# A change to a kernel

A Trainium2 kernel in raw Bass. Each change is traced through the code before it is run; then its result is given, and at the end why.

## The inputs

From the reference program:

~~~python
kernel_name = 'mk_gnn_resnorm_d1_gnn_r8_14d9f1'
_drawn_inputs = setup_inputs
def setup_inputs(seed: int=0):
    np.random.seed(seed)
    _w = jnp.asarray
    def _rec_inputs():
        import jax
        import jax.numpy as jnp
        _gk = jax.random.key(seed)
        x = -0.0006008 + 1.001 * jax.random.normal(jax.random.fold_in(_gk, 1), (6250, 256), jnp.float32)
        src = jax.random.randint(jax.random.fold_in(_gk, 2), (100000,), 0, 6250, jnp.int32)
        dst = jax.random.randint(jax.random.fold_in(_gk, 3), (100000,), 0, 6250, jnp.int32)
        _o = jnp.argsort(dst, stable=True)
        src = src[_o]
        dst = dst[_o]
        return (x, src, dst)
    x, src, dst = _rec_inputs()
    def _L0_gnn_setup():
        import jax, jax.numpy as jnp
        import numpy as np
        N_NODES = 1250
        N_EDGES = 40000
        D = 256
        key = jax.random.key(seed)
        k1, k2, k3, k4, k5 = jax.random.split(key, 5)
        x = jax.random.normal(k1, (N_NODES, D), dtype=jnp.float32)
        src = jax.random.randint(k2, (N_EDGES,), 0, N_NODES, dtype=jnp.int32)
        dst = jax.random.randint(k3, (N_EDGES,), 0, N_NODES, dtype=jnp.int32)
        s = 1.0 / np.sqrt(D)
        theta_w = jax.random.uniform(k4, (D, D), jnp.float32, -s, s)
        theta_b = jnp.zeros((D,), jnp.float32)
        phi_w = jax.random.uniform(k5, (D, D), jnp.float32, -s, s)
        phi_b = jnp.zeros((D,), jnp.float32)
        return {'x': x, 'src': src, 'dst': dst, 'theta_w': theta_w, 'theta_b': theta_b, 'phi_w': phi_w, 'phi_b': phi_b}
    _L0_gnn_all = _L0_gnn_setup()
    _L0_gnn_in = {k: v for k, v in _L0_gnn_all.items() if k in ('theta_w', 'theta_b', 'phi_w', 'phi_b')}
    del _L0_gnn_all
    return {'x': x, 'src': src, 'dst': dst, 'L0_gnn_theta_w': _L0_gnn_in['theta_w'], 'L0_gnn_theta_b': _L0_gnn_in['theta_b'], 'L0_gnn_phi_w': _L0_gnn_in['phi_w'], 'L0_gnn_phi_b': _L0_gnn_in['phi_b']}
def setup_inputs(seed=0):
    import zlib
    import numpy as np
    out = dict(_drawn_inputs(seed))
    spreads = {'L0_gnn_theta_b': (0.0, 0.1), 'L0_gnn_phi_b': (0.0, 0.1)}
    factors = {}
    for name, (base, spread) in spreads.items():
        noise = np.random.default_rng([zlib.crc32(name.encode()), seed]).standard_normal(out[name].shape)
        drawn = base * np.exp(spread * noise) if base else spread * noise
        out[name] = jnp.asarray(drawn.astype(out[name].dtype))
    for name, factor in factors.items():
        out[name] = (out[name] * factor).astype(out[name].dtype)
    return out
~~~

## The kernel

This version passes the check below.

~~~python
from contextlib import ExitStack
import concourse.bass as bass
from concourse import mybir
P = 128
ALU = mybir.AluOpType
ACT = mybir.ActivationFunctionType
F32 = mybir.dt.float32
BF16 = mybir.dt.bfloat16
I32 = mybir.dt.int32
AX_X = mybir.AxisListType.X
FLT_MAX = 3.4028234663852886e38
EPS = 1e-5
CHUNK = 7
PARTS = (4, 3)
GROUP = 3
HELD = 6
EARLY = 51
def build(nc, x, xt, src, dst, theta_t, phi_t, theta_b, phi_b, out):
    N, D = x.shape
    NT = (N + P - 1) // P
    KC = D // P
    STEPS = src.shape[1]
    CHUNKS = NT // CHUNK
    SLOTS = HELD * GROUP
    HALF = 2 * D
    EMPTY = P * STEPS
    FAR = 1 << 20
    LAST_ROWS = N - (NT - 1) * P
    assert NT % CHUNK == 0 and CHUNKS % 2 == 1 and D % P == 0 and sum(PARTS) == CHUNK
    assert HALF < STEPS <= 2 * HALF and NT * P <= 1 << 13 and 2 * CHUNK <= SLOTS
    START = list(range(0, STEPS, GROUP))
    STOP = [min(k + GROUP, STEPS) for k in START]
    NG = len(START)
    EARLY_GROUPS = [6 + 2 * e for e in range(EARLY)]
    EARLY_OF = {START[g]: e for e, g in enumerate(EARLY_GROUPS)}
    CONVERT_AT = {2 * e: e for e in range(EARLY)}
    MARK_AT = {4 + 4 * t: t for t in range(NT)}
    EDGES_AT, ENDS_AT = 4 + 4 * NT, 8 + 4 * NT
    A_AT = {204 + t: t for t in range(NT)}
    X_TILES = 4
    X_AT = {112 + 8 * i: i for i in range((NT - 1) // X_TILES)}
    EMPTIED = EARLY_GROUPS[-1] + 1
    assert (NT - 1) % X_TILES == 0 and EMPTIED < min(X_AT) and max(X_AT) < NG
    assert ENDS_AT < NG and max(A_AT) < NG and CONVERT_AT.keys() <= set(range(NG))
    GATHERED = [k for k in range(STEPS) if k not in EARLY_OF]
    PLACE = {k: i % SLOTS for i, k in enumerate(GATHERED)}
    LANDED = 8
    ARRIVED, arrived = [], [0] * LANDED
    for g in range(NG):
        arrived[g % LANDED] += 16 * sum(k in PLACE for k in range(START[g], STOP[g]) if k != STEPS - 1)
        ARRIVED.append(arrived[g % LANDED])
    TAIL = [(NT - 1, 1, SLOTS - 2)]
    TAIL += [(4 * i, 4, 4 * (i % 4)) for i in range((NT - 1) // 4 - 1)]
    TAIL += [(NT - 5, 2, 12), (NT - 3, 1, 14), (NT - 2, 1, 15)]
    LAST_USER = []
    for j, (_, n, slot) in enumerate(TAIL):
        LAST_USER.append(max((i for i in range(j) if TAIL[i][2] < slot + n and slot < TAIL[i][2] + TAIL[i][1]),
                             default=None))
    NORMALISED = [sum(n for _, n, _ in TAIL[:j + 1]) for j in range(len(TAIL))]
    with ExitStack() as ctx:
        def sb(name, shape, dt=F32):
            return ctx.enter_context(nc.sbuf_tensor(name, shape, dt))
        def ps(name, shape):
            return ctx.enter_context(nc.psum_tensor(name, shape, F32))
        def sem(name):
            return ctx.enter_context(nc.semaphore(name))
        b_table = nc.dram_tensor("b_table", (NT * P, D), F32).ap()
        runmax = nc.dram_tensor("runmax", (P * STEPS + 1, D), F32).ap()
        runmax_by_p = runmax[0:P * STEPS].rearrange("(p k) d -> p k d", p=P)
        xt_sb = sb("xt_sb", [P, 2 * CHUNK, KC, P])
        theta_sb = sb("theta_sb", [P, KC, D])
        diff_sb = sb("diff_sb", [P, KC, D])
        bias = sb("bias", [P, D])
        bias2 = sb("bias2", [P, D])
        early = sb("early", [P, max(EARLY, NT), D])
        x_sb = early[:, 0:NT, :]
        a_sb = sb("a_sb", [P, NT, D])
        rows = sb("rows", [P, SLOTS, D])
        hist = sb("hist", [P, SLOTS, D])
        idx = sb("idx", [P, STEPS], I32)
        reset = sb("reset", [P, STEPS])
        none = sb("none", [P, D])
        hi = sb("hi", [P, STEPS], BF16)
        lo = sb("lo", [P, STEPS], BF16)
        signs = sb("signs", [P, STEPS], BF16)
        reached = sb("reached", [P, P], BF16)
        row_of = sb("row_of", [P, P], BF16)
        p_col = sb("p_col", [P, 1], BF16)
        first_node = sb("first_node", [P, NT])
        last_node = sb("last_node", [P, NT])
        node_up = sb("node_up", [P, NT])
        in_row = sb("in_row", [P, NT])
        edges = sb("edges", [P, NT + 1])
        end = sb("end", [P, NT])
        has = sb("has", [P, NT])
        move_down = sb("move_down", [P, P])
        to_first = sb("to_first", [P, P])
        conv_t = sb("conv_t", [P, KC, P])
        cols_i = sb("cols_i", [P, P], I32)
        part_i = sb("part_i", [P, 1], I32)
        cols = sb("cols", [P, P])
        cols_b = sb("cols_b", [P, P], BF16)
        part = sb("part", [P, 1])
        ident = sb("ident", [P, P])
        ones = sb("ones", [P, P])
        small = sb("small", [P, 16])
        fix_row = sb("fix_row", [P, 1], I32)
        diag = sb("diag", [P, P])
        carry_on = sb("carry_on", [P, P])
        scanned = sb("scanned", [P, KC, P + 1])
        fix = sb("fix", [P, D])
        end_row = sb("end_row", [P, NT], I32)
        stats = sb("stats", [P, SLOTS, 6])
        meanvar = sb("meanvar", [P, SLOTS, 2])
        sd = sb("sd", [P, SLOTS])
        eps = sb("eps", [P, 1])
        rstd = sb("rstd", [P, SLOTS])
        shift = sb("shift", [P, SLOTS])
        hist_flat = hist[:].rearrange("p u d -> p (u d)")
        dwin = hist_flat[:, 0:STEPS + 2].bitcast(I32)
        flag = hist_flat[:, 1000:1000 + STEPS]
        pos = hist_flat[:, 2000:2000 + STEPS]
        pos_i = hist_flat[:, 3000:3000 + STEPS].bitcast(I32)
        assert STEPS + 2 <= 1000 and (SLOTS - 1) * D >= 3000 + STEPS
        acc = ps("acc", [P, 4, D])
        ps_t = ps("ps_t", [P, 2, D])
        ps_b = ps("ps_b", [P, 2, D])
        ps_a = [ps("ps_a0", [P, 2, D]), ps("ps_a1", [P, 2, D])]
        ps_d = ps("ps_d", [P, 4, D])
        dst_rows = ps_d[:].rearrange("p j d -> p (j d)")
        rows_of_nodes = dst_rows[:, 4 * D - NT:4 * D]
        assert STEPS <= 4 * D - NT
        b_psum = [acc[:, 0, :], acc[:, 2, :], ps_t[:, 0, :], ps_b[:, 0, :], ps_a[0][:, 0, :], ps_a[1][:, 0, :],
                  ps_d[:, 0, :]]
        assert len(b_psum) == CHUNK
        s_w = sem("weights_loaded")
        s_xt = [[sem(f"xt_chunk_loaded{h}_{part}") for part in range(2)] for h in range(2)]
        s_idx = sem("src_loaded")
        s_dst = sem("dst_loaded")
        s_bias = sem("bias_loaded")
        s_iota = sem("iotas_made")
        s_diff = sem("diff_made")
        s_bmm = sem("b_tile_in_psum")
        s_bev = sem("b_tile_evacuated")
        s_bout = [sem(f"b_chunk_written{h}") for h in range(2)]
        s_prep = sem("prep_steps")
        s_const = sem("constants_ready")
        s_flags = sem("flags_spread")
        s_none = sem("empty_row_made")
        s_noneout = sem("empty_row_written")
        s_xrows = sem("x_rows_gathered")
        s_ct = sem("rows_transposed")
        s_cte = sem("transposed_rows_copied")
        s_cb = sem("rows_converted")
        s_cbe = sem("converted_rows_copied")
        s_got = [sem(f"rows_gathered{i}") for i in range(LANDED)]
        s_got_end = sem("last_row_gathered")
        s_fold = sem("steps_folded")
        s_copied = sem("groups_copied")
        s_hout = [sem(f"maxima_written{i}") for i in range(HELD)]
        s_reached = sem("reached_rows_marked")
        s_rowof = sem("rows_of_nodes_marked")
        s_dstrow = sem("dst_rows_of_nodes_in_psum")
        s_inrow = sem("edges_compared_in_row")
        s_edges = sem("edges_up_to_nodes")
        s_former = sem("edges_up_to_former_nodes")
        s_ends = sem("last_edges_ready")
        s_at = [sem(f"xt_tile_loaded{i}") for i in range(2 * CHUNK)]
        s_amm = sem("a_tile_in_psum")
        s_aev = sem("a_tile_evacuated")
        s_pad = sem("short_tile_cleared")
        s_x = sem("x_loaded")
        s_lastt = sem("last_maxima_transposed")
        s_scan = sem("partitions_scanned")
        s_carry = sem("carries_by_partition")
        s_fixin = sem("fix_rows_gathered")
        s_fixed = sem("fix_rows_ready")
        s_fixout = sem("fix_rows_written")
        s_max = [sem(f"node_maxima_gathered{j}") for j in range(len(TAIL))]
        s_taken = sem("node_maxima_added")
        s_o = sem("output_steps")
        s_var = sem("variances_ready")
        s_sd = sem("deviations_ready")
        s_scale = sem("scales_ready")
        s_norm = sem("tiles_normalised")
        s_out = [sem(f"output_written{j}") for j in range(len(TAIL))]
        block = ctx.enter_context(nc.Block())
        @block.sync
        def _(sp):
            by_chunk = xt.rearrange("(c j) p k n -> c p j (k n)", j=CHUNK)
            xt_flat = xt_sb[:].rearrange("p j k n -> p j (k n)")
            table = b_table.rearrange("(c j p) d -> c p j d", j=CHUNK, p=P)
            def load(c, part):
                h = c % 2
                at = slice(PARTS[0] * part, PARTS[0] + PARTS[1] * part)
                sp.dma_start(xt_flat[:, h * CHUNK + at.start:h * CHUNK + at.stop],
                             by_chunk[c][:, at]).then_inc(s_xt[h][part], 16)
            sp.dma_start(idx[:], src).then_inc(s_idx, 16)
            sp.dma_start(theta_sb[:], theta_t.rearrange("(c p) d -> p c d", p=P)).then_inc(s_w, 16)
            sp.dma_start(diff_sb[:], phi_t.rearrange("(c p) d -> p c d", p=P)).then_inc(s_w, 16)
            for c in range(2):
                for part in range(2):
                    load(c, part)
            for c in range(CHUNKS):
                h = c % 2
                if c + 2 < CHUNKS:
                    sp.wait_ge(s_bmm, c * CHUNK + PARTS[0])
                    load(c + 2, 0)
                    sp.wait_ge(s_bmm, (c + 1) * CHUNK)
                    load(c + 2, 1)
                sp.wait_ge(s_bev, (c + 1) * CHUNK)
                sp.dma_start(table[c], rows[:, h * CHUNK:(h + 1) * CHUNK, :]).then_inc(s_bout[h], 16)
            sp.wait_ge(s_none, 1)
            sp.dma_start(runmax[EMPTY:EMPTY + 1, :], none[0:1, :]).then_inc(s_noneout, 16)
            by_load = x[0:(NT - 1) * P].rearrange("(c t p) d -> c p t d", p=P, t=X_TILES)
            def load_tile(t):
                if t >= 2 * CHUNK:
                    sp.wait_ge(s_amm, t - 2 * CHUNK + 1)
                sp.dma_start(xt_flat[:, t % (2 * CHUNK)],
                             xt[t].rearrange("p k n -> p (k n)")).then_inc(s_at[t % (2 * CHUNK)], 16)
            sp.wait_ge(s_bmm, NT)
            for t in range(2 * CHUNK):
                load_tile(t)
            for g in range(NG):
                n, slot = STOP[g] - START[g], g % HELD * GROUP
                sp.wait_ge(s_copied, g + 1)
                sp.dma_start(runmax_by_p[:, START[g]:STOP[g], :],
                             hist[:, slot:slot + n, :]).then_inc(s_hout[g % HELD], 16)
                if g == EMPTIED:
                    sp.wait_ge(s_pad, 1)
                    sp.dma_start(x_sb[0:LAST_ROWS, NT - 1, :], x[(NT - 1) * P:N]).then_inc(s_x, 16)
                if g in X_AT:
                    i = X_AT[g]
                    sp.dma_start(x_sb[:, i * X_TILES:(i + 1) * X_TILES, :], by_load[i]).then_inc(s_x, 16)
                if g in A_AT and A_AT[g] + 2 * CHUNK - 2 < NT and A_AT[g] >= 2:
                    load_tile(A_AT[g] + 2 * CHUNK - 2)
            out_tiles = out[0:(NT - 1) * P].rearrange("(t p) d -> p t d", p=P)
            for j, (t, n, slot) in enumerate(TAIL):
                sp.wait_ge(s_norm, NORMALISED[j])
                if t == NT - 1:
                    sp.dma_start(out[t * P:N], hist[0:LAST_ROWS, slot, :]).then_inc(s_out[j], 16)
                else:
                    sp.dma_start(out_tiles[:, t:t + n, :], hist[:, slot:slot + n, :]).then_inc(s_out[j], 16)
            for j in range(len(TAIL)):
                sp.wait_ge(s_out[j], 16)
        @block.gpsimd
        def _(pool):
            nc.gpsimd.iota(cols_i[:], pattern=[[1, P]], base=0, channel_multiplier=0).then_inc(s_iota, 1)
            nc.gpsimd.iota(part_i[:], pattern=[[1, 1]], base=0, channel_multiplier=1).then_inc(s_iota, 1)
            nc.gpsimd.iota(pos_i, pattern=[[1, STEPS]], base=0, channel_multiplier=0).then_inc(s_iota, 1)
            pool.wait_ge(s_idx, 16)
            for k, e in EARLY_OF.items():
                pool.indirect_dma_start(
                    out=early[:, e, :], out_offset=None, in_=x,
                    in_offset=bass.IndirectOffsetOnAxis(ap=idx[:, k:k + 1], axis=0)
                ).then_inc(s_xrows, 16)
            pool.wait_ge(s_bout[0], 16 * (CHUNKS + 1) // 2)
            pool.wait_ge(s_bout[1], 16 * (CHUNKS // 2))
            for g in range(NG):
                these = [k for k in range(START[g], STOP[g]) if k in PLACE]
                last = GATHERED.index(these[-1])
                if last >= SLOTS:
                    pool.wait_ge(s_fold, GATHERED[last - SLOTS] + 1)
                for k in these:
                    pool.indirect_dma_start(
                        out=rows[:, PLACE[k], :], out_offset=None, in_=b_table,
                        in_offset=bass.IndirectOffsetOnAxis(ap=idx[:, k:k + 1], axis=0)
                    ).then_inc(s_got[g % LANDED] if k < STEPS - 1 else s_got_end, 16)
            for i in range(HELD):
                pool.wait_ge(s_hout[i], 16 * len(range(i, NG, HELD)))
            pool.wait_ge(s_ends, 1)
            pool.wait_ge(s_noneout, 16)
            pool.indirect_dma_start(
                out=fix[:], out_offset=None, in_=runmax,
                in_offset=bass.IndirectOffsetOnAxis(ap=fix_row[:], axis=0),
                bounds_check=P * STEPS - 1, oob_is_err=False).then_inc(s_fixin, 16)
            pool.wait_ge(s_fixed, 1)
            pool.indirect_dma_start(
                out=runmax, out_offset=bass.IndirectOffsetOnAxis(ap=fix_row[:], axis=0), in_=fix[:],
                in_offset=None, bounds_check=P * STEPS - 1, oob_is_err=False).then_inc(s_fixout, 16)
            pool.wait_ge(s_fixout, 16)
            for j, (t, n, slot) in enumerate(TAIL):
                if LAST_USER[j] is not None:
                    pool.wait_ge(s_taken, LAST_USER[j] + 1)
                for i in range(n):
                    pool.indirect_dma_start(
                        out=rows[:, slot + i, :], out_offset=None, in_=runmax,
                        in_offset=bass.IndirectOffsetOnAxis(ap=end_row[:, t + i:t + i + 1], axis=0)
                    ).then_inc(s_max[j], 16)
        @block.scalar
        def _(act):
            act.dma_start(dwin, dst).then_inc(s_dst, 16)
            act.dma_start(bias[:], theta_b.rearrange("(a d) -> a d", a=1).broadcast_to([P, D])).then_inc(s_bias, 16)
            act.dma_start(bias2[:], phi_b.rearrange("(a d) -> a d", a=1).broadcast_to([P, D])).then_inc(s_bias, 16)
            for t in range(NT):
                c, j = divmod(t, CHUNK)
                if j == 0 and c >= 2:
                    act.wait_ge(s_bout[c % 2], 16 * (c // 2))
                act.wait_ge(s_bmm, t + 1)
                nc.scalar.copy(rows[:, c % 2 * CHUNK + j, :], b_psum[j]).then_inc(s_bev, 1)
            act.wait_ge(s_const, 1)
            act.wait_ge(s_xrows, 16 * EARLY)
            for g in range(NG):
                if g in CONVERT_AT:
                    e = CONVERT_AT[g]
                    if e:
                        act.wait_ge(s_cb, e)
                        nc.scalar.copy(early[:, e - 1, :], ps_b[:, 0, :]).then_inc(s_cbe, 1)
                    act.wait_ge(s_ct, e + 1)
                    nc.scalar.copy(conv_t[:].rearrange("p k n -> p (k n)"), ps_t[:, 0, :]).then_inc(s_cte, 1)
                if g == 2 * EARLY:
                    act.wait_ge(s_cb, EARLY)
                    nc.scalar.copy(early[:, EARLY - 1, :], ps_b[:, 0, :]).then_inc(s_cbe, 1)
                n, slot, at = STOP[g] - START[g], g % HELD * GROUP, g % 2 * 2
                act.wait_ge(s_fold, STOP[g])
                if g >= HELD:
                    act.wait_ge(s_hout[g % HELD], 16 * (g // HELD))
                nc.scalar.copy(hist[:, slot:slot + n - 1, :], acc[:, at:at + n - 1, :]).then_inc(s_copied, 1)
                if g in MARK_AT:
                    t = MARK_AT[g]
                    act.wait_ge(s_dstrow, t + 1)
                    nc.scalar.activation(signs[:], dst_rows[:, 0:STEPS], ACT.Sign, bias=node_up[:, t:t + 1],
                                         scale=-1.0, accum_out=in_row[:, t:t + 1]).then_inc(s_inrow, 1)
            for i in range(HELD):
                act.wait_ge(s_hout[i], 16 * len(range(i, NG, HELD)))
            for j, (_, n, slot) in enumerate(TAIL):
                these = slice(slot, slot + n)
                act.wait_ge(s_var, j + 1)
                nc.scalar.activation(sd[:, these], meanvar[:, these, 1], ACT.Sqrt,
                                     bias=eps[:, 0:1]).then_inc(s_sd, 1)
                act.wait_ge(s_scale, j + 1)
                for i in range(slot, slot + n):
                    nc.scalar.activation(hist[:, i, :], hist[:, i, :], ACT.Identity, scale=rstd[:, i:i + 1],
                                         bias=shift[:, i:i + 1]).then_inc(s_norm, 1)
        @block.tensor
        def _(pe):
            pe.wait_ge(s_diff, 1)
            for t in range(NT):
                c, j = divmod(t, CHUNK)
                h = c % 2
                if j in (0, PARTS[0]):
                    pe.wait_ge(s_xt[h][j > 0], 16 * (c // 2 + 1))
                if c:
                    pe.wait_ge(s_bev, t - CHUNK + 1)
                for k in range(KC):
                    mm = pe.matmul(b_psum[j], xt_sb[:, h * CHUNK + j, k, :], diff_sb[:, k, :],
                                   start=(k == 0), stop=(k == KC - 1))
                mm.then_inc(s_bmm, 1)
            pe.wait_ge(s_bev, NT)
            pe.wait_ge(s_const, 1)
            pe.matmul(ps_b[:, 0, 0:P], ones[:], diag[:], start=True, stop=True).then_inc(s_flags, 1)
            pe.wait_ge(s_const, 2)
            pe.wait_ge(s_xrows, 16 * EARLY)
            def product(e):
                pe.wait_ge(s_cte, e + 1)
                if e:
                    pe.wait_ge(s_cbe, e)
                for k in range(KC):
                    mm = pe.matmul(ps_b[:, 0, :], conv_t[:, k, :], diff_sb[:, k, :],
                                   start=(k == 0), stop=(k == KC - 1))
                mm.then_inc(s_cb, 1)
            for g in range(NG):
                if g in CONVERT_AT:
                    e = CONVERT_AT[g]
                    if e:
                        product(e - 1)
                    for k in range(KC):
                        mm = pe.transpose(ps_t[:, 0, k * P:(k + 1) * P], early[:, e, k * P:(k + 1) * P], ident[:])
                    mm.then_inc(s_ct, 1)
                if g == 2 * EARLY:
                    product(EARLY - 1)
                if g in MARK_AT:
                    t = MARK_AT[g]
                    pe.wait_ge(s_rowof, t + 1)
                    if t:
                        pe.wait_ge(s_inrow, t)
                    for at, n in ((0, HALF), (HALF, STEPS - HALF)):
                        pe.matmul(dst_rows[:, at:at + n], row_of[:], hi[:, at:at + n], start=True, stop=False)
                        pe.matmul(dst_rows[:, at:at + n], row_of[:], lo[:, at:at + n], start=False, stop=True)
                    pe.matmul(rows_of_nodes[:, t:t + 1], row_of[:], p_col[:], start=True,
                              stop=True).then_inc(s_dstrow, 1)
                if g == EDGES_AT:
                    pe.wait_ge(s_edges, 1)
                    pe.matmul(ps_d[:, 0, 0:NT], move_down[:], edges[:, 1:NT + 1], start=True, stop=False)
                    pe.matmul(ps_d[:, 0, 0:NT], to_first[:], edges[:, 0:NT], start=False,
                              stop=True).then_inc(s_former, 1)
                if g in A_AT:
                    t = A_AT[g]
                    pe.wait_ge(s_at[t % (2 * CHUNK)], 16 * (t // (2 * CHUNK) + 1))
                    if t >= 2:
                        pe.wait_ge(s_aev, t - 1)
                    for k in range(KC):
                        mm = pe.matmul(ps_a[t % 2][:, 0, :], xt_sb[:, t % (2 * CHUNK), k, :], theta_sb[:, k, :],
                                       start=(k == 0), stop=(k == KC - 1))
                    mm.then_inc(s_amm, 1)
            pe.wait_ge(s_cbe, EARLY)
            pe.wait_ge(s_fold, STEPS)
            end_slot = (NG - 1) % HELD * GROUP + STOP[-1] - START[-1] - 1
            for k in range(KC):
                mm = pe.transpose(ps_t[:, 0, k * P:(k + 1) * P], hist[:, end_slot, k * P:(k + 1) * P], ident[:])
            mm.then_inc(s_lastt, 1)
            pe.wait_ge(s_scan, KC)
            for k in range(KC):
                mm = pe.transpose(ps_b[:, 0, k * P:(k + 1) * P], scanned[:, k, 0:P], ident[:])
            mm.then_inc(s_carry, 1)
        @block.vector
        def _(dve):
            prep = [0]
            def then(ins):
                prep[0] += 1
                ins.then_inc(s_prep, 1)
                dve.wait_ge(s_prep, prep[0])
            dve.wait_ge(s_w, 32)
            nc.vector.tensor_tensor(diff_sb[:], diff_sb[:], theta_sb[:], ALU.subtract).then_inc(s_diff, 1)
            dve.wait_ge(s_iota, 3)
            nc.vector.tensor_copy(cols[:], cols_i[:])
            nc.vector.tensor_copy(cols_b[:], cols_i[:])
            nc.vector.tensor_copy(pos, pos_i)
            then(nc.vector.tensor_copy(part[:], part_i[:]))
            nc.vector.tensor_scalar(ident[:], cols[:], part[:, 0:1], None, ALU.is_equal)
            then(nc.vector.tensor_scalar(small[:, 6:7], part[:], 1.0, None, ALU.add))
            nc.vector.tensor_scalar(move_down[:], cols[:], small[:, 6:7], None, ALU.is_equal)
            then(nc.vector.tensor_scalar(small[:, 10:11], part[:], float(P - 1), None, ALU.is_equal))
            nc.vector.tensor_scalar(to_first[:], cols[:], 0.0, small[:, 10:11], ALU.is_equal, ALU.mult)
            nc.vector.tensor_copy(p_col[:], part[:])
            then(nc.vector.tensor_scalar(small[:, 11:12], part[:], 0.5, None, ALU.add))
            nc.vector.tensor_scalar(node_up[:], cols[:, 0:NT], float(P), small[:, 11:12], ALU.mult, ALU.add)
            nc.vector.memset(edges[:, 0:1], 0.0)
            nc.vector.memset(ones[:], 1.0)
            nc.vector.memset(fix[:], 0.0)
            nc.vector.memset(eps[:], EPS)
            nc.vector.memset(scanned[:, :, 0:1], 0.0)
            nc.vector.memset(none[:], -FLT_MAX).then_inc(s_none, 1)
            dve.wait_ge(s_dst, 16)
            cur, before, after = dwin[:, 1:STEPS + 1], dwin[:, 0:STEPS], dwin[:, 2:STEPS + 2]
            then(nc.vector.tensor_tensor(flag, cur, before, ALU.not_equal))
            nc.vector.tensor_copy(small[:, 0:1], flag[:, 0:1])
            nc.vector.tensor_scalar(reset[:], flag, -2.0, 1.0, ALU.mult, ALU.add)
            then(nc.vector.tensor_reduce(small[:, 1:2], flag, AX_X, ALU.max))
            nc.vector.tensor_scalar(reset[:], reset[:], FLT_MAX, None, ALU.mult)
            then(nc.vector.tensor_tensor(flag, cur, after, ALU.not_equal))
            then(nc.vector.scalar_tensor_tensor(flag, flag, -4096.0, pos, ALU.mult, ALU.add))
            then(nc.vector.tensor_reduce(small[:, 2:3], flag, AX_X, ALU.min))
            then(nc.vector.scalar_tensor_tensor(small[:, 3:4], small[:, 2:3], 0.0, small[:, 0:1],
                                                ALU.is_ge, ALU.add))
            then(nc.vector.tensor_scalar(small[:, 3:4], small[:, 3:4], float(FAR), 4096.0, ALU.mult, ALU.add))
            then(nc.vector.scalar_tensor_tensor(small[:, 4:5], part[:], float(STEPS), small[:, 3:4],
                                                ALU.mult, ALU.add))
            then(nc.vector.tensor_tensor(small[:, 5:6], small[:, 4:5], small[:, 2:3], ALU.add))
            nc.vector.tensor_copy(fix_row[:], small[:, 5:6])
            then(nc.vector.tensor_scalar(pos_i, cur, ~127, None, ALU.bitwise_and))
            nc.vector.tensor_copy(hi[:], pos_i)
            nc.vector.tensor_copy(small[:, 7:8], dwin[:, 0:1])
            then(nc.vector.tensor_copy(small[:, 9:10], dwin[:, STEPS:STEPS + 1]))
            nc.vector.tensor_scalar(first_node[:], cols[:, 0:NT], float(-P), small[:, 7:8], ALU.mult, ALU.add)
            nc.vector.tensor_scalar(last_node[:], cols[:, 0:NT], float(-P), small[:, 9:10], ALU.mult, ALU.add)
            then(nc.vector.tensor_scalar(pos.bitcast(I32), cur, 127, None, ALU.bitwise_and))
            nc.vector.tensor_copy(lo[:], pos.bitcast(I32))
            then(nc.vector.tensor_scalar(diag[:], ident[:], small[:, 1:2], None, ALU.mult))
            dve.wait_ge(s_bias, 32)
            nc.vector.tensor_tensor(bias[:], bias[:], bias2[:], ALU.add).then_inc(s_const, 1)
            dve.wait_ge(s_const, 1)
            dve.wait_ge(s_flags, 1)
            then(nc.vector.tensor_scalar(carry_on[:], ps_b[:, 0, 0:P], -2.0, 1.0, ALU.mult, ALU.add))
            nc.vector.tensor_scalar(carry_on[:], carry_on[:], FLT_MAX, None, ALU.mult).then_inc(s_const, 1)
            dve.wait_ge(s_none, 1)
            def row_at(k):
                return rows[:, PLACE[k], :] if k in PLACE else early[:, EARLY_OF[k], :]
            former = none[:]
            for g in range(NG):
                n, slot, at = STOP[g] - START[g], g % HELD * GROUP, g % 2 * 2
                if START[g] in EARLY_OF:
                    dve.wait_ge(s_cbe, EARLY_OF[START[g]] + 1)
                if g >= 2:
                    dve.wait_ge(s_copied, g - 1)
                for s in range(n):
                    k = START[g] + s
                    if k in PLACE and k == STEPS - 1:
                        dve.wait_ge(s_got_end, 16)
                    elif k in PLACE and (s == 0 or START[g] in EARLY_OF and s == 1):
                        dve.wait_ge(s_got[g % LANDED], ARRIVED[g])
                    new = acc[:, at + s, :] if s < n - 1 else hist[:, slot + n - 1, :]
                    if s == n - 1 and g >= HELD:
                        dve.wait_ge(s_hout[g % HELD], 16 * (g // HELD))
                    if k:
                        dve.wait_ge(s_fold, k)
                    nc.vector.scalar_tensor_tensor(new, former, reset[:, k:k + 1], row_at(k),
                                                   ALU.min, ALU.max).then_inc(s_fold, 1)
                    former = new
                if g in MARK_AT:
                    t = MARK_AT[g]
                    nc.vector.tensor_scalar(reached[:], cols_b[:], first_node[:, t:t + 1], None,
                                            ALU.is_ge).then_inc(s_reached, 1)
                    dve.wait_ge(s_reached, t + 1)
                    if t:
                        dve.wait_ge(s_dstrow, t)
                    nc.vector.scalar_tensor_tensor(row_of[:], cols_b[:], last_node[:, t:t + 1], reached[:], ALU.is_lt,
                                                   ALU.mult).then_inc(s_rowof, 1)
                if g == EDGES_AT:
                    dve.wait_ge(s_inrow, NT)
                    then(nc.vector.tensor_scalar(in_row[:], in_row[:], 0.5, 0.5 * STEPS, ALU.mult, ALU.add))
                    nc.vector.scalar_tensor_tensor(edges[:, 1:NT + 1], rows_of_nodes, float(STEPS), in_row[:],
                                                   ALU.mult, ALU.add).then_inc(s_edges, 1)
                if g == ENDS_AT:
                    dve.wait_ge(s_edges, 1)
                    dve.wait_ge(s_former, 1)
                    then(nc.vector.tensor_tensor(has[:], edges[:, 1:NT + 1], ps_d[:, 0, 0:NT], ALU.is_gt))
                    then(nc.vector.scalar_tensor_tensor(end[:], edges[:, 1:NT + 1], -1.0 - EMPTY, has[:], ALU.add,
                                                        ALU.mult))
                    nc.vector.tensor_scalar(end_row[:], end[:], float(EMPTY), None, ALU.add).then_inc(s_ends, 1)
                if g == EMPTIED:
                    dve.wait_ge(s_fold, STOP[g])
                    nc.vector.memset(x_sb[96:P, NT - 1, :], 0.0).then_inc(s_pad, 1)
                if g in A_AT:
                    t = A_AT[g]
                    dve.wait_ge(s_amm, t + 1)
                    nc.vector.tensor_tensor(a_sb[:, t, :], ps_a[t % 2][:, 0, :], bias[:], ALU.add).then_inc(s_aev, 1)
            dve.wait_ge(s_lastt, 1)
            for k in range(KC):
                nc.vector.tensor_tensor_scan(scanned[:, k, 1:P + 1], carry_on[:], ps_t[:, 0, k * P:(k + 1) * P],
                                             -FLT_MAX, ALU.min, ALU.max).then_inc(s_scan, 1)
            dve.wait_ge(s_carry, 1)
            dve.wait_ge(s_fixin, 16)
            nc.vector.tensor_tensor(fix[:], fix[:], ps_b[:, 0, :], ALU.max).then_inc(s_fixed, 1)
            done = [0]
            def step(ins):
                done[0] += 1
                ins.then_inc(s_o, 1)
            def scales(j):
                _, n, slot = TAIL[j]
                these = slice(slot, slot + n)
                dve.wait_ge(s_o, done[0])
                nc.vector.scalar_tensor_tensor(shift[:, these], meanvar[:, these, 0], -1.0, rstd[:, these],
                                               ALU.mult, ALU.mult).then_inc(s_scale, 1)
            def deviations(j):
                _, n, slot = TAIL[j]
                dve.wait_ge(s_sd, j + 1)
                step(nc.vector.reciprocal(rstd[:, slot:slot + n], sd[:, slot:slot + n]))
            dve.wait_ge(s_x, 16 * (len(X_AT) + 1))
            dve.wait_ge(s_aev, NT)
            for i in range(HELD):
                dve.wait_ge(s_hout[i], 16 * len(range(i, NG, HELD)))
            for j, (t, n, slot) in enumerate(TAIL):
                y, z = a_sb[:, t:t + n, :], hist[:, slot:slot + n, :]
                dve.wait_ge(s_max[j], 16 * n)
                nc.vector.tensor_tensor(y, y, rows[:, slot:slot + n, :], ALU.add).then_inc(s_taken, 1)
                if j:
                    deviations(j - 1)
                dve.wait_ge(s_taken, j + 1)
                step(nc.vector.scalar_tensor_tensor(y, y, FLT_MAX, y, ALU.is_le, ALU.mult))
                if j:
                    scales(j - 1)
                if LAST_USER[j] is not None:
                    for i in range(j):
                        if TAIL[i][2] < slot + n and slot < TAIL[i][2] + TAIL[i][1]:
                            dve.wait_ge(s_out[i], 16)
                dve.wait_ge(s_o, done[0])
                step(nc.vector.scalar_tensor_tensor(z, y, 0.0, x_sb[:, t:t + n, :], ALU.max, ALU.add))
                dve.wait_ge(s_o, done[0])
                for i in range(slot, slot + n):
                    step(nc.vector.bn_stats(stats[:, i, :], hist[:, i, :]))
                dve.wait_ge(s_o, done[0])
                for i in range(slot, slot + n):
                    last = nc.vector.bn_aggr(meanvar[:, i, :], stats[:, i, :])
                    if i < slot + n - 1:
                        step(last)
                last.then_inc(s_var, 1)
            deviations(len(TAIL) - 1)
            scales(len(TAIL) - 1)
_INS = ["x", "xt", "src", "dst", "theta_t", "phi_t", "theta_b", "phi_b"]
def kernel(x, src, dst, L0_gnn_theta_w, L0_gnn_theta_b, L0_gnn_phi_w, L0_gnn_phi_b):
    import numpy as np
    import concourse.bacc as bacc
    from concourse.bass_utils import run_bass_kernel_spmd
    x = np.asarray(x)
    n, d = x.shape
    tiles = (n + P - 1) // P
    padded = np.zeros((tiles * P, d), x.dtype)
    padded[:n] = x
    xt = padded.reshape(tiles, P, d // P, P).transpose(0, 3, 2, 1)
    edges = np.asarray(src).shape[0]
    steps = (edges + P - 1) // P
    by_p = np.zeros(P * steps, np.asarray(src).dtype)
    by_p[:edges] = np.asarray(src)
    line = np.full(P * steps + 2, tiles * P, np.asarray(dst).dtype)
    line[0] = -1
    line[1:edges + 1] = np.asarray(dst)
    windows = np.stack([line[p * steps:p * steps + steps + 2] for p in range(P)])
    arrays = {
        "x": x, "xt": xt, "src": by_p.reshape(P, steps), "dst": windows,
        "theta_t": np.asarray(L0_gnn_theta_w).T, "phi_t": np.asarray(L0_gnn_phi_w).T,
        "theta_b": np.asarray(L0_gnn_theta_b), "phi_b": np.asarray(L0_gnn_phi_b),
    }
    nc = bacc.Bacc("TRN2", target_bir_lowering=False, num_devices=1)
    ins, args = {}, []
    for name in _INS:
        a = np.ascontiguousarray(arrays[name])
        ins[f"in_{name}"] = a
        args.append(nc.dram_tensor(f"in_{name}", a.shape, mybir.dt.from_np(a.dtype), kind="ExternalInput").ap())
    out = nc.dram_tensor("out", (n, d), F32, kind="ExternalOutput").ap()
    build(nc, *args, out)
    r = run_bass_kernel_spmd(nc, [ins], core_ids=[0])
    return r.results[0]["out"]
~~~

## The check

Each version is built for the chip and then run in the instruction-level simulator with its race detector on. The run must end, and the outputs must be finite and agree with the reference within bounds. A version can fail by a data race, a semaphore race, a deadlock, NaN or inf, wrong values, a read of memory that it has not written, or a refusal by the build. The simulator fills memory that was never written with NaN and refuses most reads of bytes that still belong to an earlier tile. The race detector takes semaphore waits and drains, with what follows from them, as order. Queue order serves between TensorE's matmuls and transposes, except in the row-tile case below; on another engine it does not order a compute instruction's write after an earlier compute instruction's read, whatever the distance. It also counts as data races, when nothing orders them, two engines on one PSUM bank and 32-partition quadrant, reads included; two matmuls from different row tiles of one tiling mode into one bank and quadrant; and two Pool instructions in which different Q7 cores both read or both write the same 16 partitions, the cores being counted from each operand's start partition. A wait on an engine's compute instruction covers its earlier compute instructions. Most reads of SBUF or PSUM bytes last written under another tensor's name are refused, padding included.

## Change 1, to the kernel above

~~~diff
--- before.py
+++ after.py
@@ -40,6 +40,10 @@
     X_TILES = 4
     X_AT = {112 + 8 * i: i for i in range((NT - 1) // X_TILES)}
     EMPTIED = EARLY_GROUPS[-1] + 1
+    LATE = NG - 8
+    KEPT = START[LATE]
+    LATE_STEPS = STEPS - KEPT
+    assert ENDS_AT < LATE
     assert (NT - 1) % X_TILES == 0 and EMPTIED < min(X_AT) and max(X_AT) < NG
     assert ENDS_AT < NG and max(A_AT) < NG and CONVERT_AT.keys() <= set(range(NG))
     GATHERED = [k for k in range(STEPS) if k not in EARLY_OF]
@@ -66,7 +70,8 @@
             return ctx.enter_context(nc.semaphore(name))
         b_table = nc.dram_tensor("b_table", (NT * P, D), F32).ap()
         runmax = nc.dram_tensor("runmax", (P * STEPS + 1, D), F32).ap()
-        runmax_by_p = runmax[0:P * STEPS].rearrange("(p k) d -> p k d", p=P)
+        kept_by_p = runmax[0:P * KEPT].rearrange("(p k) d -> p k d", p=P)
+        late_by_p = runmax[P * KEPT:P * STEPS].rearrange("(p k) d -> p k d", p=P)
         xt_sb = sb("xt_sb", [P, 2 * CHUNK, KC, P])
         theta_sb = sb("theta_sb", [P, KC, D])
         diff_sb = sb("diff_sb", [P, KC, D])
@@ -92,6 +97,8 @@
         in_row = sb("in_row", [P, NT])
         edges = sb("edges", [P, NT + 1])
         end = sb("end", [P, NT])
+        is_late = sb("is_late", [P, NT])
+        moved = sb("moved", [P, NT])
         has = sb("has", [P, NT])
         move_down = sb("move_down", [P, P])
         to_first = sb("to_first", [P, P])
@@ -109,6 +116,8 @@
         carry_on = sb("carry_on", [P, P])
         scanned = sb("scanned", [P, KC, P + 1])
         fix = sb("fix", [P, D])
+        late_max = sb("late_max", [P, D])
+        is_fix = sb("is_fix", [P, LATE_STEPS])
         end_row = sb("end_row", [P, NT], I32)
         stats = sb("stats", [P, SLOTS, 6])
         meanvar = sb("meanvar", [P, SLOTS, 2])
@@ -174,6 +183,8 @@
         s_scan = sem("partitions_scanned")
         s_carry = sem("carries_by_partition")
         s_fixin = sem("fix_rows_gathered")
+        s_late = sem("late_steps_looked_at")
+        s_best = sem("fix_rows_of_partitions")
         s_fixed = sem("fix_rows_ready")
         s_fixout = sem("fix_rows_written")
         s_max = [sem(f"node_maxima_gathered{j}") for j in range(len(TAIL))]
@@ -223,9 +234,12 @@
                 load_tile(t)
             for g in range(NG):
                 n, slot = STOP[g] - START[g], g % HELD * GROUP
-                sp.wait_ge(s_copied, g + 1)
-                sp.dma_start(runmax_by_p[:, START[g]:STOP[g], :],
-                             hist[:, slot:slot + n, :]).then_inc(s_hout[g % HELD], 16)
+                if g < LATE:
+                    sp.wait_ge(s_copied, g + 1)
+                else:
+                    sp.wait_ge(s_fold, STOP[g])
+                to = kept_by_p[:, START[g]:STOP[g], :] if g < LATE else late_by_p[:, START[g] - KEPT:STOP[g] - KEPT, :]
+                sp.dma_start(to, hist[:, slot:slot + n, :]).then_inc(s_hout[g % HELD], 16)
                 if g == EMPTIED:
                     sp.wait_ge(s_pad, 1)
                     sp.dma_start(x_sb[0:LAST_ROWS, NT - 1, :], x[(NT - 1) * P:N]).then_inc(s_x, 16)
@@ -267,16 +281,18 @@
                         in_offset=bass.IndirectOffsetOnAxis(ap=idx[:, k:k + 1], axis=0)
                     ).then_inc(s_got[g % LANDED] if k < STEPS - 1 else s_got_end, 16)
             for i in range(HELD):
-                pool.wait_ge(s_hout[i], 16 * len(range(i, NG, HELD)))
+                pool.wait_ge(s_hout[i], 16 * len(range(i, LATE, HELD)))
+            pool.indirect_dma_start(
+                out=fix[:], out_offset=None, in_=runmax[0:P * KEPT],
+                in_offset=bass.IndirectOffsetOnAxis(ap=fix_row[:], axis=0),
+                bounds_check=P * KEPT - 1, oob_is_err=False).then_inc(s_fixin, 16)
             pool.wait_ge(s_ends, 1)
             pool.wait_ge(s_noneout, 16)
-            pool.indirect_dma_start(
-                out=fix[:], out_offset=None, in_=runmax,
-                in_offset=bass.IndirectOffsetOnAxis(ap=fix_row[:], axis=0),
-                bounds_check=P * STEPS - 1, oob_is_err=False).then_inc(s_fixin, 16)
+            for i in range(HELD):
+                pool.wait_ge(s_hout[i], 16 * len(range(i, NG, HELD)))
             pool.wait_ge(s_fixed, 1)
             pool.indirect_dma_start(
-                out=runmax, out_offset=bass.IndirectOffsetOnAxis(ap=fix_row[:], axis=0), in_=fix[:],
+                out=runmax, out_offset=bass.IndirectOffsetOnAxis(ap=fix_row[:], axis=0), in_=late_max[:],
                 in_offset=None, bounds_check=P * STEPS - 1, oob_is_err=False).then_inc(s_fixout, 16)
             pool.wait_ge(s_fixout, 16)
             for j, (t, n, slot) in enumerate(TAIL):
@@ -311,6 +327,8 @@
                 if g == 2 * EARLY:
                     act.wait_ge(s_cb, EARLY)
                     nc.scalar.copy(early[:, EARLY - 1, :], ps_b[:, 0, :]).then_inc(s_cbe, 1)
+                if g == LATE:
+                    break
                 n, slot, at = STOP[g] - START[g], g % HELD * GROUP, g % 2 * 2
                 act.wait_ge(s_fold, STOP[g])
                 if g >= HELD:
@@ -427,7 +445,8 @@
             nc.vector.tensor_scalar(node_up[:], cols[:, 0:NT], float(P), small[:, 11:12], ALU.mult, ALU.add)
             nc.vector.memset(edges[:, 0:1], 0.0)
             nc.vector.memset(ones[:], 1.0)
-            nc.vector.memset(fix[:], 0.0)
+            nc.vector.memset(fix[:], -FLT_MAX)
+            nc.vector.memset(late_max[:], -FLT_MAX)
             nc.vector.memset(eps[:], EPS)
             nc.vector.memset(scanned[:, :, 0:1], 0.0)
             nc.vector.memset(none[:], -FLT_MAX).then_inc(s_none, 1)
@@ -444,10 +463,18 @@
             then(nc.vector.scalar_tensor_tensor(small[:, 3:4], small[:, 2:3], 0.0, small[:, 0:1],
                                                 ALU.is_ge, ALU.add))
             then(nc.vector.tensor_scalar(small[:, 3:4], small[:, 3:4], float(FAR), 4096.0, ALU.mult, ALU.add))
-            then(nc.vector.scalar_tensor_tensor(small[:, 4:5], part[:], float(STEPS), small[:, 3:4],
+            then(nc.vector.scalar_tensor_tensor(small[:, 12:13], small[:, 2:3], float(-KEPT), small[:, 3:4],
+                                                ALU.add, ALU.add))
+            nc.vector.tensor_scalar(small[:, 13:14], part[:], float(LATE_STEPS - KEPT), float((P - 1) * KEPT), ALU.mult,
+                                    ALU.add)
+            then(nc.vector.scalar_tensor_tensor(small[:, 4:5], part[:], float(KEPT), small[:, 12:13],
                                                 ALU.mult, ALU.add))
-            then(nc.vector.tensor_tensor(small[:, 5:6], small[:, 4:5], small[:, 2:3], ALU.add))
-            nc.vector.tensor_copy(fix_row[:], small[:, 5:6])
+            then(nc.vector.scalar_tensor_tensor(small[:, 13:14], small[:, 12:13], 0.0, small[:, 13:14], ALU.is_ge,
+                                                ALU.mult))
+            nc.vector.scalar_tensor_tensor(fix_row[:], small[:, 4:5], float(KEPT), small[:, 13:14], ALU.add, ALU.add)
+            then(nc.vector.tensor_scalar(is_fix[:], cols[:, 0:LATE_STEPS], small[:, 12:13], 2.0, ALU.is_equal,
+                                         ALU.mult))
+            then(nc.vector.tensor_scalar(is_fix[:], is_fix[:], 1.0, FLT_MAX, ALU.subtract, ALU.mult))
             then(nc.vector.tensor_scalar(pos_i, cur, ~127, None, ALU.bitwise_and))
             nc.vector.tensor_copy(hi[:], pos_i)
             nc.vector.tensor_copy(small[:, 7:8], dwin[:, 0:1])
@@ -471,7 +498,7 @@
                 n, slot, at = STOP[g] - START[g], g % HELD * GROUP, g % 2 * 2
                 if START[g] in EARLY_OF:
                     dve.wait_ge(s_cbe, EARLY_OF[START[g]] + 1)
-                if g >= 2:
+                if 2 <= g < LATE:
                     dve.wait_ge(s_copied, g - 1)
                 for s in range(n):
                     k = START[g] + s
@@ -479,14 +506,21 @@
                         dve.wait_ge(s_got_end, 16)
                     elif k in PLACE and (s == 0 or START[g] in EARLY_OF and s == 1):
                         dve.wait_ge(s_got[g % LANDED], ARRIVED[g])
-                    new = acc[:, at + s, :] if s < n - 1 else hist[:, slot + n - 1, :]
-                    if s == n - 1 and g >= HELD:
+                    new = acc[:, at + s, :] if s < n - 1 and g < LATE else hist[:, slot + s, :]
+                    if s == (n - 1 if g < LATE else 0) and g >= HELD:
                         dve.wait_ge(s_hout[g % HELD], 16 * (g // HELD))
                     if k:
                         dve.wait_ge(s_fold, k)
                     nc.vector.scalar_tensor_tensor(new, former, reset[:, k:k + 1], row_at(k),
                                                    ALU.min, ALU.max).then_inc(s_fold, 1)
                     former = new
+                    if g >= LATE and k < STEPS - 1:
+                        i = k - START[LATE]
+                        dve.wait_ge(s_fold, k + 1)
+                        if i:
+                            dve.wait_ge(s_late, i)
+                        nc.vector.scalar_tensor_tensor(late_max[:], new, is_fix[:, i:i + 1], late_max[:], ALU.min,
+                                                       ALU.max).then_inc(s_late, 1)
                 if g in MARK_AT:
                     t = MARK_AT[g]
                     nc.vector.tensor_scalar(reached[:], cols_b[:], first_node[:, t:t + 1], None,
@@ -500,13 +534,21 @@
                     dve.wait_ge(s_inrow, NT)
                     then(nc.vector.tensor_scalar(in_row[:], in_row[:], 0.5, 0.5 * STEPS, ALU.mult, ALU.add))
                     nc.vector.scalar_tensor_tensor(edges[:, 1:NT + 1], rows_of_nodes, float(STEPS), in_row[:],
-                                                   ALU.mult, ALU.add).then_inc(s_edges, 1)
+                                                   ALU.mult, ALU.add)
+                    nc.vector.tensor_scalar(is_late[:], in_row[:], KEPT + 0.5, None, ALU.is_gt)
+                    nc.vector.tensor_scalar(moved[:], rows_of_nodes, float(LATE_STEPS - KEPT), float(P * KEPT), ALU.mult,
+                                            ALU.add)
+                    then(nc.vector.scalar_tensor_tensor(end[:], rows_of_nodes, float(KEPT), in_row[:], ALU.mult,
+                                                        ALU.add))
+                    nc.vector.scalar_tensor_tensor(end[:], is_late[:], float(-KEPT), end[:], ALU.mult, ALU.add)
+                    then(nc.vector.scalar_tensor_tensor(is_late[:], in_row[:], 0.5, is_late[:], ALU.is_lt, ALU.add))
+                    then(nc.vector.tensor_tensor(moved[:], moved[:], is_late[:], ALU.mult))
+                    nc.vector.tensor_tensor(end[:], end[:], moved[:], ALU.add).then_inc(s_edges, 1)
                 if g == ENDS_AT:
                     dve.wait_ge(s_edges, 1)
                     dve.wait_ge(s_former, 1)
                     then(nc.vector.tensor_tensor(has[:], edges[:, 1:NT + 1], ps_d[:, 0, 0:NT], ALU.is_gt))
-                    then(nc.vector.scalar_tensor_tensor(end[:], edges[:, 1:NT + 1], -1.0 - EMPTY, has[:], ALU.add,
-                                                        ALU.mult))
+                    then(nc.vector.scalar_tensor_tensor(end[:], end[:], -1.0 - EMPTY, has[:], ALU.add, ALU.mult))
                     nc.vector.tensor_scalar(end_row[:], end[:], float(EMPTY), None, ALU.add).then_inc(s_ends, 1)
                 if g == EMPTIED:
                     dve.wait_ge(s_fold, STOP[g])
@@ -515,13 +557,20 @@
                     t = A_AT[g]
                     dve.wait_ge(s_amm, t + 1)
                     nc.vector.tensor_tensor(a_sb[:, t, :], ps_a[t % 2][:, 0, :], bias[:], ALU.add).then_inc(s_aev, 1)
+            dve.wait_ge(s_fold, STEPS)
+            dve.wait_ge(s_late, LATE_STEPS - 1)
+            nc.vector.scalar_tensor_tensor(late_max[:], former, is_fix[:, LATE_STEPS - 1:LATE_STEPS], late_max[:],
+                                           ALU.min, ALU.max).then_inc(s_late, 1)
             dve.wait_ge(s_lastt, 1)
             for k in range(KC):
                 nc.vector.tensor_tensor_scan(scanned[:, k, 1:P + 1], carry_on[:], ps_t[:, 0, k * P:(k + 1) * P],
                                              -FLT_MAX, ALU.min, ALU.max).then_inc(s_scan, 1)
+            dve.wait_ge(s_late, LATE_STEPS)
+            dve.wait_ge(s_fixin, 16)
+            nc.vector.tensor_tensor(late_max[:], late_max[:], fix[:], ALU.max).then_inc(s_best, 1)
+            dve.wait_ge(s_best, 1)
             dve.wait_ge(s_carry, 1)
-            dve.wait_ge(s_fixin, 16)
-            nc.vector.tensor_tensor(fix[:], fix[:], ps_b[:, 0, :], ALU.max).then_inc(s_fixed, 1)
+            nc.vector.tensor_tensor(late_max[:], late_max[:], ps_b[:, 0, :], ALU.max).then_inc(s_fixed, 1)
             done = [0]
             def step(ins):
                 done[0] += 1
~~~

### Trace

1. The hunks in order.
- Constants: `LATE`, `KEPT`, `LATE_STEPS`.
- `runmax` is split into `kept_by_p` and `late_by_p`.
- New SBUF tensors `is_late`, `moved`, `late_max`, `is_fix`; new semaphores `s_late`, `s_best`.
- SP: wait and destination change for `g >= LATE`.
- Pool: the `fix` gather moves earlier with a smaller source, and the scatter takes `late_max`.
- ACT: `break` at `LATE`.
- DVE prep: new memsets, `small[:, 12:14]`, `fix_row`, `is_fix`.
- DVE folds: late groups write `hist` only, plus the `late_max` op.
- DVE at `EDGES_AT` and `ENDS_AT`: new address arithmetic in `end`, `is_late`, `moved`.
- DVE after the loop: last late op, then the merge with `fix` and the carries.

2. Numbers. NT = 49, STEPS = 782, NG = 261 (the last group has 2 steps), LATE = 253, KEPT = 759, LATE_STEPS = 23. ENDS_AT = 204 and the largest key of A_AT is 252, so both come before 253. MARK_AT ends at 196 and CONVERT_AT at 100, so the ACT `break` at 253 drops only copies. `s_copied` ends at 253; SP asks at most 253 and DVE, under `2 <= g < LATE`, at most 251. Nothing is left waiting.

3. Do late folds overwrite `hist` that is still being stored? At g=253, s=0, DVE waits `s_hout[1]` >= 16*42; groups 1, 7, ..., 247 are 42. At 258 it waits 16*43 on index 0 (0..252), at 259 it waits 16*43 on index 1. SP stores late groups after `s_fold >= STOP[g]`, and every late writer is DVE. Group 259 also overwrites slots that the late ops i=0..2 read; before it, the op i=17 waited `s_late >= 17`, which covers those reads. Group 260 likewise. Ordered.

4. Can Pool's partial wait on `s_hout[i]` be met by other increments? DMA 258 is issued only after fold 258, which waited for 43 complete stores on index 0. DMA 253 follows fold 253, which waited for 42 on index 1. So each count belongs to fixed stores. The gather reads rows 0..97151, all stored by groups below 253, while late stores go to rows 97152 and up; the ranges are disjoint. The memset of `fix` and the write of `fix_row` precede the folds on DVE and reach Pool through `s_fold`, `s_copied` and `s_hout`.

5. Is `fix_row` right? With first end e, `small[:, 12]` is e-4096-759+4096 = e-759. The kept case gives 759p+e. The late case adds p*(23-759)+127*759, giving 97152+23p+(e-759), the late layout. Invalid rows carry FAR = 1048576, beyond both bounds checks, and `small[:, 13]` is at least 2921, so nothing pulls them back. The second write of column 13 comes after a `then` that covers the first. Late rows are skipped by the gather and leave -FLT_MAX in `fix`.

6. `is_fix`: equality times 2, minus 1, times FLT_MAX gives plus or minus FLT_MAX, so `min` then `max` selects exactly one step. i runs 0..21 in the loop and 22 after it, within 23 columns. Both ops use `then`. `late_max` is set in prep and each in-place op waits for the former one through `s_late`; the last two steps wait on 23 and on `s_best`. `end_slot` is 2*3+1 = 7, where fold 781 writes. Only one operand of the carry merge is in PSUM.

7. Node addresses, for row r and count c. c >= 760: 759r+c-759+r*(23-759)+97152 = 97152+23r+(c-759), less 1 later: correct. c between 1 and 759: 759r+c-1: correct. c = 0 means the last step of row r-1: 97152+23r-1: correct. Row 0 with c=0 has `has` = 0.

8. Ordering inside the `EDGES_AT` block, instruction by instruction. After `then` on `in_row`:
- (a) `edges` op, no increment;
- (b) `is_late` is written;
- (c) `moved` is written;
- (d) `end` is written under `then`, whose wait covers a to c;
- (e) `nc.vector.scalar_tensor_tensor(end[:], is_late[:], float(-KEPT), end[:], ALU.mult, ALU.add)`, which reads `is_late`, with no increment and no wait after it;
- (f) `then(nc.vector.scalar_tensor_tensor(is_late[:], in_row[:], 0.5, is_late[:], ALU.is_lt, ALU.add))`, which writes `is_late`.

Does anything order f's write after e's read? `then` attaches its increment to f and waits after f, so the last wait before f is the one of d, before e was issued. No semaphore value shows that e has finished. Both are Vector instructions, and under the check queue order there does not order a write after an earlier read. The Trainium skill's VectorE page describes a drain between ops as a start-to-start gap and not as a visibility fence; it is no explicit drain instruction either.

9. Could this be a pattern that the older code also leaves bare? At `EMPTIED` it places `dve.wait_ge(s_fold, STOP[g])` before the memset over `early`, a write over bytes that an earlier DVE fold read. In prep, the rewrite of `flag` follows a `then` that covers its readers. Nothing comparable stands between e and f.

10. The rest of the block. `moved` is rewritten after the `then` of f. The last `end` op follows two waits that cover e. PE reads `edges` after `s_edges`, and its matmuls go to the first bank of `ps_d` while DVE's reads of `rows_of_nodes` were in the second, all before that increment. `ENDS_AT` waits `s_edges` before touching `end`.

11. Weighing. The addresses, counts, late folds and gather all hold. One place does not: the write of `is_late` in f against its read in e, unordered on every schedule, at g=200. It would be reported as a data race on SBUF before any output is compared. The values themselves would probably come out right. The forecast is a data race.

Verdict before the run: it fails with a data race (chance of passing: 6 in 100).

### Result

The version passed the check. It also gave the right result on a Trainium2 chip.

## Why change 1 passed

A near version failed with a data race:

~~~text
RaceCondition: Single-core race (core 0)
READ(hist) without proper synchronization with prior op WRITE(hist) which is DVE instruction #1013, but this READ is only synchronized with DVE instructions through #1012.
[cut]
~~~

From that version to this one:

~~~diff
--- before.py
+++ after.py
@@ -558,4 +558,5 @@
                     dve.wait_ge(s_amm, t + 1)
                     nc.vector.tensor_tensor(a_sb[:, t, :], ps_a[t % 2][:, 0, :], bias[:], ALU.add).then_inc(s_aev, 1)
+            dve.wait_ge(s_fold, STEPS)
             dve.wait_ge(s_late, LATE_STEPS - 1)
             nc.vector.scalar_tensor_tensor(late_max[:], former, is_fix[:, LATE_STEPS - 1:LATE_STEPS], late_max[:],
~~~

The tightest place is the last `late_max` op, after the loop. It reads `former`, which is `hist[:, 7]`, written by the fold of k = 781. Inside the loop `dve.wait_ge(s_fold, k + 1)` guards such a read, but k = 781 is excluded by `k < STEPS - 1`. `dve.wait_ge(s_fold, STEPS)` does that work: 782 is reached only when that fold completes.

`dve.wait_ge(s_late, LATE_STEPS - 1)` cannot replace it. Count 22 comes from the op on k = 780, issued just before the last fold. The message fits: the `READ(hist)` is synchronised through DVE #1012, likely that op, while #1013 is the write, likely the fold. The rule is from the check's wording, the message and the VectorE page: on VectorE a same-engine read after write needs a wait or an explicit drain.

Recounted, the row layout holds: 128 × 759 = 97152, and late rows are 97152 + 23p + (e − 759).

The `is_late` write after a read, which the trace blamed, stands in this passing version with no wait between the two ops. The detector did not report it; no printed line or message says why, so its acceptance sits against the check's wording on queue order. On the chip, the skill pages give VectorE a strict FIFO, which likely makes this pair harmless; the run there was right.

The trace in hindsight. Step 11 went wrong in what it built on step 8. It named `nc.vector.scalar_tensor_tensor(end[:], is_late[:], float(-KEPT), end[:], ALU.mult, ALU.add)` and the following in-place write of `is_late` as a race certain on every schedule. No wait does stand between them, but the version passed, so the certainty was too strong. Step 8 also leaned on the VectorE page's DRAIN warning, which is measured for a read after a write; here a later write follows an earlier read over the same 49 columns, in an in-order engine. That made harm to values unlikely, as step 11 half admits, yet how the detector would treat the pair is not settled by any printed line.

Step 6 closed the late chain by "23 and on `s_best`" and never said what orders the read of `former` after fold 781. The exclusion `k < STEPS - 1` beside the added `dve.wait_ge(s_fold, STEPS)` showed it. Its "selects exactly one step" is also too strong: a partition whose first end lies before step 759, or that has no valid fix row, matches no late step and keeps -FLT_MAX in `late_max`. The counts and addresses in steps 2 to 7 otherwise recount correctly.

To carry over. When the last trip's consumer is moved out of a Vector loop, check that its own wait covers the last producer, since the counter of the preceding consumers stops one instruction short. Keep a write after an earlier read on the Vector queue apart from a read after a write: the measured stale reads on the VectorE page are of the second kind.
